# A change to a kernel

A Trainium2 kernel in raw Bass. Each change is traced through the code before it is run; then its result is given, and at the end why.

## The inputs

The reference program's inputs, by name, type and shape:

~~~text
x: float32 [8, 112, 256]
ctx_1024: float32 [8, 375, 256]
condB_tau: float32 [8]
fside_BxS2_0: float32 [8, 375]
condB_pt: float32 [8]
_lenS2: int32 [8]
L0_xcond_Wq: float32 [256, 256]
L0_xcond_bq: float32 [256]
L0_xcond_Wk: float32 [256, 256]
L0_xcond_bk: float32 [256]
L0_xcond_Wv: float32 [256, 256]
L0_xcond_bv: float32 [256]
L0_xcond_Wo: float32 [256, 256]
L0_xcond_bo: float32 [256]
L0_ffn_w1: float32 [1024, 256]
L0_ffn_conv_w: float32 [1024, 1, 3]
L0_ffn_conv_b: float32 [1024]
L0_ffn_w2: float32 [256, 1024]
L1_xcond_W_a: float32 [256, 256]
L1_xcond_W_c: float32 [256, 512]
L1_ffn_W1: float32 [8, 256, 1024]
L1_ffn_b1: float32 [8, 1024]
L1_ffn_W2: float32 [8, 1024, 256]
L1_ffn_b2: float32 [8, 256]
L1_ffn_Wr: float32 [256, 8]
L1_ffn_br: float32 [8]
~~~

## The kernel

This version passes the check below. Parts that the changes do not touch are left out, as marked.

~~~python
import concourse.bass as bass
from concourse import mybir
from contextlib import ExitStack, nullcontext
def pixart_block(nc, A, out):
    fp32 = mybir.dt.float32
    bf16 = mybir.dt.bfloat16
    i32 = mybir.dt.int32
    ALU = mybir.AluOpType
    ACT = mybir.ActivationFunctionType
    X = mybir.AxisListType.X
    B, T, D = A["x"].shape
    L = A["ctx_1024"].shape[1]
    NH, DK = 16, 16
    KT = 3
    LT = L // KT
    DC = D // 128
# ... lines 17 to 23 stand in the diff
    FB = F1 + D
# ... lines 25 to 31 left out
    MAGIC = 12582912.0
# ... lines 33 to 35 left out
    with ctx:
        def sb(name, shape, dt=fp32):
            return ctx.enter_context(nc.sbuf_tensor(name, shape, dt))
        def sem(name):
            return ctx.enter_context(nc.semaphore(name))
        def dram(name, shape, dt=fp32):
            return nc.dram_tensor(name, shape, dt).ap()
# ... lines 43 to 52 left out
        EW = DC * F1 + M1 * D
        W = sb("W", [128, NE, EW])
# ... lines 55 to 64 left out
        pexp = [carve(KT * HG * T).rearrange("p (k n) -> p k n", k=KT) for _ in range(2)]
        vaug = [carve(KT * NH * 32).rearrange("p (k h c) -> p k h c", k=KT, h=NH) for _ in range(2)]
# ... lines 67 to 79 stand in the diff
        WvT = sb("WvT", [128, DC, D])
# ... lines 81 to 97 stand in the diff
        expo = sb("expo", [128, 1])
# ... lines 99 to 108 left out
        def hb(rows, *dims, dt=fp32):
            n = 1
            for d in dims:
                n *= d
            words = n if dt == fp32 else (n + 1) // 2
            a = used[0]
            used[0] += words
            assert used[0] <= HOLD, used[0]
            v = hold[0:rows, a:a + words]
            if dt != fp32:
                v = v.bitcast(dt)
            if len(dims) == 2:
                v = v.rearrange("p (a b) -> p a b", a=dims[0])
# ... lines 122 to 128 stand in the diff
        qr = hb(128, DC, T)
# ... lines 130 to 136 left out
        xn = hb(T, D)
# ... lines 138 to 146 stand in the diff
        zero = hb(128, D + 1)
# ... lines 148 to 154 left out
        tT = hb(128, DC, T)
# ... lines 156 to 179 left out
        oh, m_d3, m_e3, base = (hb(T, B, NE) for _ in range(4))
# ... lines 181 to 188 left out
        tid = hb(128, 4).bitcast(i32)
# ... lines 190 to 196 stand in the diff
        nm = sb("nm", [T, 3, NH], bf16)
        nmT = sb("nmT", [3 * NH, T], bf16)
        bst = sb("bst", [T, 4, 6])
        mv = sb("mv", [T, 4, 2])
# ... lines 201 to 208 stand in the diff
        ps = ctx.enter_context(nc.psum_tensor("ps", [128, 8, 512], fp32))
        pS = [ps[:, i, :] for i in range(3)]
        pU = ps[:, 3, :]
        pO = ps[:, 4, :]
        pAB = ps[:, 5:7, :]
        pC = ps[:, 7, :]
# ... lines 215 to 217 left out
        alT_sb = sem("alT_sb")
# ... lines 219 to 250 stand in the diff
        dve_step = sem("dve_step")
# ... lines 252 to 267 left out
        idents = sem("idents")
# ... lines 269 to 293 left out
        ones_made = sem("ones_made")
# ... lines 295 to 303 left out
        q_written = sem("q_written")
# ... lines 305 to 310 stand in the diff
        sc_ps = sem("sc_ps")
# ... lines 312 to 314 left out
        t_ps = sem("t_ps")
# ... lines 316 to 326 stand in the diff
        prep_ps = sem("prep_ps")
# ... lines 328 to 363 left out
        def batch(f):
            def stage(b, *part):
                if 0 <= b < B:
                    f(b, *part)
            return stage
# ... lines 369 to 382 stand in the diff
                    rows(b)
            @batch
            def p_stackk(b):
# ... lines 386 to 395 left out
                sp.dma_start(kst[b % 2][KS:KD], d_delta[b].unsqueeze(1).to_broadcast([3, NH, L])).then_inc(kst_loaded, 16)
# ... lines 397 to 412 left out
            def u_cx(b):
                if b >= 1:
                    sp.wait_ge(c_ps, b)
                sp.dma_start(cx_t[:, :, :], A["ctx_1024"][b].rearrange("(k p) d -> p k d", p=LT)).then_inc(cxt_loaded, 16)
            @batch
            def u_mask(b):
# ... lines 419 to 423 left out
                sp.dma_start(msk[:, :, :], d_mask[b].partition_broadcast(T).rearrange("t (k l) -> t k l", k=3)).then_inc(msk_loaded, 16)
# ... lines 425 to 439 left out
            def w_eb(b):
                if b == 0:
# ... lines 442 to 444 left out
                    sp.wait_ge(filled, 4)
# ... lines 446 to 466 stand in the diff
                a_stack(i)
# ... lines 468 to 493 left out
        def _(pe):
            def mm(o, l, r, start, stop):
                return pe.matmul(o, lhsT=l, rhs=r, start=start, stop=stop, skip_group_check=True)
# ... lines 497 to 593 stand in the diff
                    for k in range(DC):
                        last = mm(pAB[:, 1, D + T * m:D + T * m + T], WqT[:, k, m, :], xn0T[:, k, :], k == 0, k == DC - 1)
                last.then_inc(q_ps, 1)
            @batch
            def a_scores(b, h):
# ... lines 599 to 601 left out
                if b >= 1 and h < 3:
                    pe.wait_ge(exp_done, KT * NG * b - 2 + h)
                if h >= 3:
                    pe.wait_ge(mx_done, NH * b + h - 2)
                mm(pS[h % 3][0:T, 0:L], qst[b % 2][0:KD, h, :], kst[b % 2][0:KD, h, :], True, True).then_inc(s_ps, 1)
            @batch
            def a_max(b):
# ... lines 609 to 611 left out
                tr(pOb[0:3 * NH, 0:T], nm[:, :, :].rearrange("p t h -> p (t h)"), idb).then_inc(nmT_ps, 1)
            @batch
            def a_scoresT(b, g):
                if g == 0:
                    pe.wait_ge(nm_loaded, 16 * (b + 1))
                for t in range(KT):
                    n = KT * g + t
                    if n >= 3:
                        pe.wait_ge(exp_done, KT * NG * b + n - 2)
# ... lines 621 to 625 left out
            def a_pv(b, g):
# ... lines 627 to 629 left out
                pe.wait_ge(exp_done, KT * NG * b + KT * (g + 1))
                for t in range(KT):
                    for j in range(HG):
                        last = mm(pO[32 * j:32 * j + 32, T * g:T * g + T], vaug[b % 2][0:LT, t, HG * g + j, :],
                                  pexp[g % 2][0:LT, t, T * j:T * j + T], t == 0, t == KT - 1)
                last.then_inc(pv_ps, 1)
# ... lines 636 to 643 stand in the diff
                    last = tr(pC[0:T, 128 * g:128 * g + 128], osb[:, T * g:T * g + T], idf)
# ... lines 645 to 658 left out
            def t_xqT(b):
                pe.wait_ge(xq_ready, b + 1)
                for k in range(DC):
                    tr(pCb[:, T * k:T * k + T], xq[:, 128 * k:128 * k + 128], idb)
# ... lines 663 to 668 stand in the diff
                for m in range(M0 // 2):
# ... lines 670 to 674 left out
            def t_amcT(b):
                pe.wait_ge(amc_ready, b + 1)
                tr(pC[0:T, 0:128], amc[:, :], idf).then_inc(amcT_ps, 1)
            @batch
            def t_dg2(b):
                pe.wait_ge(dg2_ready, b + 1)
                mm(pC[:, 128:128 + T], onesf[0:T, :], dg[:, :], True, True).then_inc(dg2_ps, 1)
# ... lines 682 to 688 left out
            def u_xn2T(b):
# ... lines 690 to 694 left out
                for k in range(DC):
                    last = tr(pU[:, T * k:T * k + T], xm[:, 128 * k:128 * k + 128], idf)
# ... lines 697 to 704 stand in the diff
                        last = mm(pU[:, T * m:T * m + T], Wa[:, k, 128 * m:128 * m + 128], xn2T[:, k, :], k == 0, k == DC - 1)
                last.then_inc(t_ps, 1)
            @batch
# ... lines 708 to 714 stand in the diff
                pe.wait_ge(al_ready, b + 1)
                for t in range(KT):
# ... lines 717 to 734 left out
            def u_router(b):
# ... lines 736 to 741 left out
                for k in range(DC):
                    last = mm(pU[0:T, 256:256 + NE], cT[:, k, :], Wr[:, k, :], k == 0, k == DC - 1)
# ... lines 744 to 752 stand in the diff
# ... lines 753 to 764 left out
# ... lines 765 to 771 stand in the diff
                u_alT(i - 3)
# ... lines 773 to 779 stand in the diff
# ... lines 780 to 788 left out
# ... lines 789 to 798 stand in the diff
            mm(pC[0:T, 0:B * NE], tri[0:T, 0:T], ohb.rearrange("t b e -> t (b e)"), True, False)
# ... lines 800 to 862 left out
        def _(act):
            def copy(dst, src):
                return act.activation(dst, src, ACT.Copy)
            def load_expert(e):
                act.dma_start(W[:, e, 0:DC * F1].rearrange("p (k f) -> p k f", k=DC),
# ... lines 868 to 919 stand in the diff
# ... lines 920 to 930 left out
# ... lines 931 to 940 stand in the diff
            @batch
            def p_kf(b):
                if b == 0:
                    act.wait_ge(bk4_made, 1)
# ... lines 945 to 953 left out
                copy(kt3[:, :, 0, :], kf).then_inc(kh_made, 1)
            @batch
            def p_km(b):
                act.wait_ge(kr_made, b + 1)
                copy(kt3[:, :, 1, :], kr).then_inc(km_made, 1)
# ... lines 959 to 971 left out
            def p_qh(b):
# ... lines 973 to 975 left out
                copy(qt3[:, :, 0, :], qf[:, :, :]).then_inc(qh_made, 1)
            @batch
            def p_qm(b):
                act.wait_ge(qr_made, b + 1)
                copy(qt3[:, :, 1, :], qr[:, :, :]).then_inc(qm_made, 1)
            @batch
            def a_exp(b, g):
                for t in range(KT):
                    n = KT * g + t
                    act.wait_ge(st_ps, KT * NG * b + n + 1)
                    if b >= 1 or g >= 2:
                        act.wait_ge(pv_ps, NG * b + g - 1)
                    act.activation(pexp[g % 2][0:LT, t, :], pS[n % 3][0:LT, 0:HG * T], ACT.Exp).then_inc(exp_done, 1)
            @batch
            def t_osb(b):
# ... lines 991 to 993 left out
                copy(osb[:, :], pO[:, 0:HG * T]).then_inc(o_evac, 1)
            @batch
            def t_onT(b):
# ... lines 997 to 999 left out
                copy(onT[:, :, :], pC[:, 0:DC * T].rearrange("p (k t) -> p k t", k=DC)).then_inc(onT_sb, 1)
            @batch
            def t_xqT(b):
# ... lines 1003 to 1007 left out
                copy(xqT[:, :, :], pCb[:, 0:DC * T].rearrange("p (k t) -> p k t", k=DC))
# ... lines 1009 to 1016 stand in the diff
                for m in range(half * M0 // 2, (half + 1) * M0 // 2):
                    last = act.activation(yc[:, m, :], hs[:, m, 1:1 + T], ACT.Identity, bias=cb[:, m:m + 1], scale=cw[:, m, 1:2])
                last.then_inc(yc_done, 1)
            @batch
            def t_tanh(b, half):
                act.wait_ge(y_ready, 2 * b + half + 1)
# ... lines 1023 to 1027 left out
            def u_xn2T(b):
# ... lines 1029 to 1031 left out
                copy(xn2T[:, :, :], pU[:, 0:DC * T].rearrange("p (k t) -> p k t", k=DC)).then_inc(xn2T_sb, 1)
            @batch
            def u_t(b):
                act.wait_ge(t_ps, b + 1)
                if b >= 1:
                    act.wait_ge(sc_ps, b)
                copy(tT[:, :, :], pU[:, 0:DC * T].rearrange("p (k t) -> p k t", k=DC)).then_inc(t_sb, 1)
            @batch
            def u_e(b):
# ... lines 1041 to 1043 left out
                act.activation(al[:, :], scr, ACT.Exp, bias=tiny[:, 8:9], accum_out=tiny[:, 9:10]).then_inc(e_ready, 1)
            @batch
            def u_alT(b):
# ... lines 1047 to 1049 left out
                copy(alT[:, :, :], pU[0:LT, 0:KT * T].rearrange("p (k t) -> p k t", k=KT)).then_inc(alT_sb, 1)
            @batch
            def u_c(b):
# ... lines 1053 to 1055 left out
                copy(cT[:, :, :], pU[:, 0:DC * T].rearrange("p (k t) -> p k t", k=DC)).then_inc(c_sb, 1)
            @batch
            def u_thx(b):
# ... lines 1059 to 1061 left out
                act.activation(thx[:, :], pU[0:T, 0:D], ACT.Tanh).then_inc(thx_ready, 1)
            @batch
            def u_router(b):
                act.wait_ge(xn3T_ps, b + 1)
# ... lines 1066 to 1078 stand in the diff
                u_e(i - 3)
# ... lines 1080 to 1091 left out
# ... lines 1092 to 1103 stand in the diff
            act.wait_ge(sel_ready, 1)
            total = blocks(act)
            for j in range(NB):
                with filled_block(act, total, j):
                    for n in range(2):
# ... lines 1109 to 1111 left out
                        act.activation(hx[:, j % 2, 512 * n:512 * n + 512], ps[:, 2 * (j % 2) + n, :], ACT.Gelu)\
# ... lines 1113 to 1120 stand in the diff
            pool.memset(expo[:, :], -0.5).then_inc(ones_made, 1)
# ... lines 1122 to 1131 stand in the diff
            def w_fill(b, n):
# ... lines 1133 to 1147 left out
            def w_eb(b, n):
                if b == 0:
# ... lines 1150 to 1152 left out
                    if n == 1:
                        pool.wait_ge(eb_step, 1)
                        pool.tensor_tensor(ebn, ebn, eb3[:, 0, :], ALU.subtract).then_inc(eb_step, 1)
# ... lines 1156 to 1158 left out
                    if n == 3:
                        pool.wait_ge(eb_step, 3)
                        pool.tensor_tensor(eb3[:, 2, :], ebn, eb3[:, 1, :], ALU.subtract).then_inc(eb_made, 1)
# ... lines 1162 to 1243 left out
        def _(dve):
            steps = [0]
            def step(ins):
                steps[0] += 1
                ins.then_inc(dve_step, 1)
                dve.wait_ge(dve_step, steps[0])
            def tt(o, a, b, op):
                return dve.tensor_tensor(o, a, b, op)
            def ts(o, a, s1, s2, op0, op1):
                return dve.tensor_scalar(o, a, s1, s2, op0, op1)
            dve.wait_ge(prep_loaded, 16)
            step(ts(prep8[:, 2, :], prep8[:, 0, :], 0.25, None, ALU.mult, ALU.bypass))
            step(dve.tensor_copy(prepb[:, 0, :], prep8[:, 2, :]))
# ... lines 1257 to 1268 stand in the diff
                    dve.wait_ge(win_loaded, 32)
# ... lines 1270 to 1278 left out
                    tt(prep8[:, 2, :], prep8[:, 2, :], prep8[:, 2, :], ALU.mult).then_inc(mask_made, 1)
            @batch
            def w_sum(b, i):
                if b == 0 and i < 2:
# ... lines 1283 to 1296 stand in the diff
                if b == 0:
                    if part == 0:
# ... lines 1299 to 1307 stand in the diff
                ts(ve[:, which:which + 1], mv[:, which, 1:2], EPS, None, ALU.add, ALU.bypass).then_inc(ln_in[which], 1)
# ... lines 1309 to 1319 left out
                ln(x0[b % 2][:, :], 0, b, xn0[:, :]).then_inc(xn0_ready, 1)
# ... lines 1321 to 1328 stand in the diff
                    last = ts(qf[:, m, :], pAB[:, 1, D + T * m:D + T * m + T], bq[:, m:m + 1], tau[:, b:b + 1],
# ... lines 1330 to 1332 left out
            def a_max(b, h):
                dve.wait_ge(s_ps, NH * b + h + 1)
                dve.tensor_reduce(mx[:, h:h + 1], pS[h % 3][0:T, 0:L], X, ALU.max).then_inc(mx_done, 1)
            @batch
            def a_neg(b):
# ... lines 1338 to 1343 left out
                tt(nm[:, 2, :], nr[:, :], nm[:, 1, :], ALU.subtract).then_inc(nm_ready, 1)
# ... lines 1345 to 1352 left out
            def t_norm(b):
                dve.wait_ge(oT_ps, b + 1)
                heads = pC[0:T, :].rearrange("t (h c) -> t h c", h=NH)
                dve.reciprocal(rs[:, :], heads[:, :, DK:DK + 1].rearrange("t h o -> t (h o)")).then_inc(recip_done, 1)
# ... lines 1357 to 1359 left out
                tt(on[:, :].rearrange("t (h d) -> t h d", h=NH), heads[:, :, 0:DK],
                   rs[:, :].unsqueeze(2).to_broadcast([T, NH, DK]), ALU.mult).then_inc(on_ready, 1)
# ... lines 1362 to 1367 left out
            def t_x1(b):
                dve.wait_ge(oproj_ps, b + 1)
                dve.wait_ge(x0b_ready, b + 1)
                tt(x1[:, :], pC[0:T, 0:D], x0b[b % 2][:, :], ALU.add).then_inc(x1_done, 1)
                dve.wait_ge(x1_done, b + 1)
                ln_stats(x1[:, :], 1)
# ... lines 1374 to 1380 stand in the diff
                step(dve.tensor_reduce(tiny[:, 4:5], xn[:, :], X, ALU.max, apply_absolute_value=True))
# ... lines 1382 to 1386 left out
                ts(dg[:, :], idf[0:T, 0:T], tiny[:, 1:2], None, ALU.mult, ALU.bypass).then_inc(xq_ready, 1)
            @batch
            def t_h(b, half):
                dve.wait_ge(xqT_sb, b + 1)
                dve.wait_ge(h_ps, 2 * b + half + 1)
# ... lines 1392 to 1394 left out
                tt(hs[:, m0:m0 + M0 // 2, 1:1 + T], pC[:, 0:M0 // 2 * T].rearrange("p (m t) -> p m t", t=T),
                   stB[:, :].unsqueeze(1).to_broadcast([128, M0 // 2, T]), ALU.mult).then_inc(h_evac, 1)
            @batch
            def t_conv(b, half):
                dve.wait_ge(h_evac, 2 * b + half + 1)
                dve.wait_ge(yc_done, 2 * b + half + 1)
# ... lines 1401 to 1410 left out
            def t_silu(b, half):
                dve.wait_ge(th_ready, 2 * b + half + 1)
# ... lines 1413 to 1452 left out
            def u_sc(b):
                dve.wait_ge(sc_ps, b + 1)
# ... lines 1455 to 1460 left out
                ts(tiny[:, 8:9], tiny[:, 6:7], -1.0, None, ALU.mult, ALU.bypass).then_inc(sc_done, 1)
# ... lines 1462 to 1477 left out
            def u_lg(b):
                dve.wait_ge(r_ps, b + 1)
                tt(lgall[:, b, :], pU[0:T, 256:256 + NE], br_b[:, :], ALU.add).then_inc(lg_ready, 1)
            for i in range(-1, B + 3):
                t_x2(i - 3)
# ... lines 1483 to 1489 stand in the diff
                t_x1(i - 2)
# ... lines 1491 to 1498 left out
                u_al(i - 3)
# ... lines 1500 to 1506 stand in the diff
                    a_max(i - 1, n)
# ... lines 1508 to 1561 left out
            dve.tensor_copy(selx, sel.unsqueeze(2).to_broadcast([3 * NE, NB, 128])).then_inc(sel_ready, 1)
            def e_xT(j):
# ... lines 1564 to 1566 left out
                dve.tensor_copy(xsT[:, j % 2], pC[:, 0:D].rearrange("p (k t) -> p k t", k=DC)).then_inc(xT_sb, 1)
# ... lines 1568 to 1578 left out
            def e_y(j):
# ... lines 1580 to 1582 left out
                dve.scalar_tensor_tensor(ysb[:, j % 2, :], pO[:, 0:D], xsb[:, j % 4, XW - 2:XW - 1], xsb[:, j % 4, D:2 * D],
                                         ALU.mult, ALU.add).then_inc(y_sb, 1)
# ... lines 1585 to 1588 left out
            for j in range(NB):
# ... lines 1590 to 1592 left out
                with filled_block(dve, total, j):
# ... lines 1594 to 1603 stand in the diff
    from concourse import mybir as _mybir
    from concourse.bass_utils import run_bass_kernel_spmd as _run
    nc = _bacc.Bacc("TRN2", target_bir_lowering=False, num_devices=1)
    arrays, aps = {}, {}
    for name in _INS:
# ... lines 1609 to 1614 stand in the diff
    return r.results[0]["out_x"]
~~~

## The check

Each version is built for the chip and then run in the instruction-level simulator with its race detector on. The run must end, and the outputs must be finite and agree with the reference within bounds. A version can fail by a data race, a semaphore race, a deadlock, NaN or inf, wrong values, a read of memory that it has not written, or a refusal by the build. The simulator fills memory that was never written with NaN and refuses most reads of bytes that still belong to an earlier tile.

## Change 1, to the kernel above

~~~diff
--- before.py
+++ after.py
@@ -17,7 +17,7 @@
     HM = NH // DC
     HG = 4
     NG = NH // HG
-    F0 = A["L0_ffn_w1"].shape[0]
+    F0 = A["w1T"].shape[1] // DC
     M0 = F0 // 128
     NE, _, F1 = A["L1_ffn_W1"].shape
     M1 = F1 // 128
@@ -67,13 +67,8 @@
         kf = carve(DC * L).rearrange("p (m l) -> p m l", m=DC)
         kr = carve(DC * L).rearrange("p (m l) -> p m l", m=DC)
         kt3 = carve(3 * DC * L // 2).bitcast(bf16).rearrange("p (m t l) -> p m t l", t=3, m=DC)
-        st3 = W[:, NE - 1, :]
-        nat_qkv = st3[:, 0:3 * 512].rearrange("p (w m d) -> p w m d", w=3, m=DC)
-        nat_o = st3[:, 1536:2048].rearrange("p (m d) -> p m d", m=DC)
-        nat_c = st3[:, 2048:3072].rearrange("p (m d) -> p m d", m=DC)
         nat_f = [W[:, 2, i * 2048:(i + 1) * 2048] for i in range(2)]
         qw_a = [W[:, 1, i * 2048:(i + 1) * 2048] for i in range(2)]
-        qw_b = [W[:, 0, i * 1024:(i + 1) * 1024].bitcast(bf16) for i in range(2)]
         eb3 = W[0:NE, 0, 2048:2048 + 3 * FB // 2].bitcast(bf16).rearrange("e (t f) -> e t f", t=3)
         WqT = sb("WqT", [128, DC, DC, 128])
         WkT = sb("WkT", [128, DC, DC, 128])
@@ -81,17 +76,21 @@
         WoT = sb("WoT", [128, DC, D])
         WcT = sb("WcT", [128, 2 * DC, D])
         Wa = sb("Wa", [128, DC, D])
-        Wr = sb("Wr", [128, DC, NE])
         w1T = sb("w1T", [128, DC, F0], bf16)
         w2T = sb("w2T", [128, M0, D], bf16)
-        bq = sb("bq", [128, DC])
+        C_ID, C_BQ, C_BK, C_BV, C_CW, C_CB, C_WR, C_TAU, C_BO, C_BR, C_END = CONST_COLS
+        consts = sb("consts", [128, C_END])
+        idf = consts[:, C_ID:C_BQ]
+        bq = consts[:, C_BQ:C_BK]
+        bk = consts[:, C_BK:C_BV]
+        bv = consts[:, C_BV:C_CW]
+        cw = consts[:, C_CW:C_CB].rearrange("p (m j) -> p m j", j=3)
+        cb = consts[:, C_CB:C_WR]
+        Wr = consts[:, C_WR:C_TAU].rearrange("p (k e) -> p k e", e=NE)
+        tau = consts[:, C_TAU:C_BO]
+        bo_b = consts[0:T, C_BO:C_BR]
+        br_b = consts[0:T, C_BR:C_END]
         bk4 = sb("bk4", [128, DC])
-        bv = sb("bv", [128, DC])
-        bo_b = sb("bo_b", [T, D])
-        br_b = sb("br_b", [T, NE])
-        cw = sb("cw", [128, M0, 3])
-        cb = sb("cb", [128, M0])
-        idf = sb("idf", [128, 128])
         idb = sb("idb", [128, 128], bf16)
         onesf = sb("onesf", [128, 128])
         onesb = sb("onesb", [128, 128], bf16)
@@ -122,7 +121,6 @@
             if len(dims) == 3:
                 v = v.rearrange("p (a b c) -> p a b c", a=dims[0], b=dims[1])
             return v
-        cx = hb(LT, KT, D)
         xn0 = hb(T, D)
         xn0T = hb(128, DC, T)
         qf = hb(128, DC, T)
@@ -138,9 +136,9 @@
         xq = hb(T, D, dt=bf16)
         xqT = hb(128, DC, T, dt=bf16)
         amc = hb(128, T)
-        cxT = [None] * 3
-        for n in range(3):
-            cxT[(B + n) % 3] = hb(128, DC, L)
+        cxT = [None] * 4
+        for n in range(4):
+            cxT[(B + n) % 4] = hb(128, DC, L)
         FREE = used[0] - DC * L
         cx_t = hb(LT, KT, D)
         x2 = hb(T, D)
@@ -190,7 +188,6 @@
         selx = w1T[0:3 * NE, :, :].rearrange("p k f -> p (k f)")[:, 0:NB * 128].rearrange("p (j c) -> p j c", j=NB)
         ebt = w2T[0:3 * NE, :, :].rearrange("p m d -> p (m d)")[:, 0:FB]
         lgall = sb("lgall", [T, B, NE])
-        tau = sb("tau", [128, B])
         mx = sb("mx", [T, NH])
         rs = sb("rs", [T, NH])
         nr = sb("nr", [T, NH])
@@ -201,8 +198,6 @@
         ve = sb("ve", [T, 4])
         rstd = sb("rstd", [T, 4])
         tiny = sb("tiny", [T, 16])
-        brow = kf[0:1].rearrange("o m l -> o (m l)")[:, 0:2 * D].rearrange("o (w d) -> o w d", w=2)
-        bperm = kr[0:1].rearrange("o m l -> o (m l)")[:, 0:2 * D].rearrange("o (w d) -> o w d", w=2)
         mi = sb("mi", [T, B], i32)
         m_g = sb("m_g", [T, 8, B])
         tri = sb("tri", [T, T], bf16)[:, :]
@@ -219,32 +214,27 @@
         al_ready = sem("al_ready")
         amcT_ps = sem("amcT_ps")
         amc_ready = sem("amc_ready")
-        bias_loaded = sem("bias_loaded")
         qr_made = sem("qr_made")
         qm_made = sem("qm_made")
         qh_made = sem("qh_made")
         bo_made = sem("bo_made")
         wscl_made = sem("wscl_made")
         win_loaded = sem("win_loaded")
-        tr_w = sem("tr_w")
-        qkvT_sb = sem("qkvT_sb")
-        qkv_loaded = sem("qkv_loaded")
         mask_written = sem("mask_written")
         mask_made = sem("mask_made")
         f_loaded = sem("f_loaded")
         eb_step = sem("eb_step")
         delta_written = sem("delta_written")
         delta_made = sem("delta_made")
-        co_loaded = sem("co_loaded")
         bk4_made = sem("bk4_made")
-        bperm_made = sem("bperm_made")
         c_ps = sem("c_ps")
         c_sb = sem("c_sb")
         cnt_ps = sem("cnt_ps")
         const_loaded = sem("const_loaded")
-        cxT_ps = sem("cxT_ps")
-        cxT_sb = sem("cxT_sb")
-        cx_loaded = sem("cx_loaded")
+        cxT_loaded = [sem(f"cxT_loaded{i}") for i in range(4)]
+        wk_loaded = sem("wk_loaded")
+        wqv_loaded = sem("wqv_loaded")
+        wlate_loaded = sem("wlate_loaded")
         cxt_loaded = sem("cxt_loaded")
         dg2_ps = sem("dg2_ps")
         dg2_ready = sem("dg2_ready")
@@ -305,6 +295,7 @@
         qst_loaded = sem("qst_loaded")
         qt3_ready = sem("qt3_ready")
         quant = sem("quant")
+        qclip = sem("qclip")
         r_ps = sem("r_ps")
         s_ps = sem("s_ps")
         sc_done = sem("sc_done")
@@ -316,11 +307,9 @@
         t_sb = sem("t_sb")
         th_ready = sem("th_ready")
         thx_ready = sem("thx_ready")
-        tr_qkv = sem("tr_qkv")
         filled = sem("filled")
         v_evac = sem("v_evac")
         v_ps = sem("v_ps")
-        w_evac = sem("w_evac")
         w_loaded = sem("w_loaded")
         wc_ps = sem("wc_ps")
         wsum_made = sem("wsum_made")
@@ -369,14 +358,17 @@
         @block.sync
         def _(sp):
             def rows(b):
-                if b >= 1:
-                    sp.wait_ge(cxT_ps, b)
-                sp.dma_start(cx[:, :, :], A["ctx_1024"][b].rearrange("(k p) d -> p k d", p=LT)).then_inc(cx_loaded, 16)
                 if b >= 2:
                     sp.wait_ge(x0b_ready, b - 1)
                 if b >= 1:
                     sp.wait_ge(xn0_ready, b)
                 sp.dma_start(x0[b % 2][:, :], A["x"][b]).then_inc(x_loaded, 16)
+            @batch
+            def p_ctx(b):
+                if b >= 4:
+                    sp.wait_ge(v_ps, b - 3)
+                    sp.wait_ge(sc_ps, b - 3)
+                sp.dma_start(cxT[b % 4][:, :, :], A["ctxT"][b]).then_inc(cxT_loaded[b % 4], 16)
             @batch
             def p_rows(b):
                 if b > 0:
@@ -446,21 +438,23 @@
                     n = NB * XW // (D + 1)
                     sp.dma_start(d_xs.rearrange("(p j) w -> p (j w)", p=128).rearrange("p (n w) -> p n w", n=n),
                                  zero.unsqueeze(1).to_broadcast([128, n, D + 1])).then_inc(zeroed, 16)
+            rows(0)
+            p_ctx(0)
+            sp.dma_start(WkT[:, :, :, :], A["WkT"]).then_inc(wk_loaded, 16)
             sp.dma_start(prep8[:, 0, :], A["fside_BxS2_0"]).then_inc(prep_loaded, 16)
-            for i, n in ((1, "Wk"), (0, "Wq"), (2, "Wv")):
-                sp.dma_start(nat_qkv[:, i], A[f"L0_xcond_{n}"].rearrange("(m p) d -> p m d", p=128)).then_inc(qkv_loaded, 16)
-            rows(0)
             sp.dma_start(prepc[:, 0:1], A["condB_pt"].unsqueeze(1)).then_inc(win_loaded, 16)
             sp.dma_start(prepi[:, :], A["_lenS2"].unsqueeze(1)).then_inc(win_loaded, 16)
-            sp.dma_start(nat_f[0].rearrange("p (m d) -> p m d", m=M0), A["L0_ffn_w1"].rearrange("(m p) d -> p m d", p=128)).then_inc(f_loaded, 16)
-            sp.dma_start(nat_f[1].rearrange("p (m d) -> p m d", m=DC), A["L0_ffn_w2"].rearrange("(m p) d -> p m d", p=128)).then_inc(f_loaded, 16)
-            sp.dma_start(nat_o, A["L0_xcond_Wo"].rearrange("(m p) d -> p m d", p=128)).then_inc(co_loaded, 16)
-            sp.dma_start(nat_c, A["L1_xcond_W_c"].rearrange("(m p) d -> p m d", p=128)).then_inc(co_loaded, 16)
+            for i, n in enumerate(("w1T", "w2T")):
+                sp.dma_start(nat_f[i], A[n]).then_inc(f_loaded, 16)
             sp.wait_ge(delta_made, 1)
             sp.dma_start(d_delta, prepb[:, :, :]).then_inc(delta_written, 16)
             sp.wait_ge(delta_written, 16)
             sp.wait_ge(filled, 2)
             for i in range(-1, B + 3):
+                if i < 2:
+                    p_ctx(i + 2)
+                if i >= 3:
+                    p_ctx(i + 1)
                 w_eb(i)
                 p_rows(i + 2)
                 u_mask(i - 1)
@@ -497,97 +491,49 @@
             def tr(o, i, ident):
                 n = i.shape[0]
                 return pe.transpose(o, i, ident[0:n, 0:n])
-            pe.wait_ge(idents, 1)
-            pe.wait_ge(qkv_loaded, 16 * 3)
-            for w in (1, 0, 2):
-                for m in range(DC):
-                    for k in range(DC):
-                        a = (k * DC + m) * 128
-                        last = tr(ps[:, w, a:a + 128], nat_qkv[:, w, m, k * 128:k * 128 + 128], idf)
-                last.then_inc(tr_qkv, 1)
-            pe.wait_ge(bperm_made, 1)
-            for w in range(2):
-                for m in range(DC):
-                    last = mm(pO[:, 2 * w + m:2 * w + m + 1], bperm[0:1, w, 128 * m:128 * m + 128], onesf[0:1, 0:1],
-                              True, True)
-            last.then_inc(prep_ps, 1)
             @batch
             def w_sum(b):
                 if b == 0:
+                    pe.wait_ge(ones_made, 1)
                     pe.wait_ge(wsum_made, 2)
                     mm(pU[:, 0:2], onesf[:, :], wsum[:, :], True, True).then_inc(prep_ps, 1)
             @batch
             def w_bo(b):
                 if b == 0:
-                    pe.wait_ge(const_loaded, 16 * 8)
-                    pe.wait_ge(w_evac, 7)
+                    pe.wait_ge(wlate_loaded, 16 * 3)
                     for k in range(DC):
                         last = mm(pU[0:T, 0:D], bv[:, k:k + 1].to_broadcast([128, T]), WoT[:, k, :], k == 0, k == DC - 1)
                     last.then_inc(prep_ps, 1)
             @batch
-            def w_tr(b, n):
-                if b == 0:
-                    bank = (pC, pU)[n % 2]
-                    bankb = bank.bitcast(bf16)
-                    if n == 0:
-                        pe.wait_ge(co_loaded, 32)
-                    if n == 1:
-                        pe.wait_ge(wscl_made, 1)
-                    if n >= 2:
-                        pe.wait_ge(w_evac, n - 1)
-                    if n == 3:
-                        pe.wait_ge(quant, 1)
-                    if n == 5:
-                        pe.wait_ge(quant, 2)
-                    for m in range(DC):
-                        if n < 2:
-                            for k in range(2):
-                                last = tr(bank[:, k * D + m * 128:k * D + m * 128 + 128],
-                                          nat_c[:, m, (2 * n + k) * 128:(2 * n + k) * 128 + 128], idf)
-                        elif n == 2:
-                            for k in range(DC):
-                                last = tr(bank[:, k * D + m * 128:k * D + m * 128 + 128], nat_o[:, m, k * 128:k * 128 + 128], idf)
-                        elif n < 5:
-                            for t in range(m * M0 // 2, (m + 1) * M0 // 2):
-                                a = t * D + (n - 3) * 128
-                                last = tr(bankb[:, t * 128:t * 128 + 128], qw_b[0][:, a:a + 128], idb)
-                        else:
-                            for t in range(4):
-                                a = m * F0 + (4 * (n - 5) + t) * 128
-                                last = tr(bankb[:, t * D + m * 128:t * D + m * 128 + 128], qw_b[1][:, a:a + 128], idb)
-                    last.then_inc(tr_w, 1)
-            @batch
             def p_cxT(b):
                 if b == 0:
-                    pe.wait_ge(qkvT_sb, 3)
-                    pe.wait_ge(bk4_made, 1)
-                pe.wait_ge(cx_loaded, 16 * (b + 1))
+                    pe.wait_ge(const_loaded, 16)
                 if b >= 1:
                     pe.wait_ge(q_evac, b)
                 if b >= 1:
                     pe.wait_ge(v_evac, b)
-                for k in range(DC):
-                    for t in range(KT):
-                        last = tr(pAB[:, k, LT * t:LT * t + LT], cx[:, t, 128 * k:128 * k + 128], idf)
-                last.then_inc(cxT_ps, 1)
                 pe.wait_ge(xn0_ready, b + 1)
                 for k in range(DC):
                     last = tr(pAB[:, k, 384:384 + T], xn0[:, 128 * k:128 * k + 128], idf)
                 last.then_inc(xn0T_ps, 1)
             @batch
             def p_k(b):
-                pe.wait_ge(cxT_sb, b + 1)
+                if b == 0:
+                    pe.wait_ge(wk_loaded, 16)
+                pe.wait_ge(cxT_loaded[b % 4], 16 * (b // 4 + 1))
                 pe.wait_ge(xn0T_sb, b + 1)
                 for m in range(DC):
                     for k in range(DC):
-                        last = mm(pAB[:, m, 0:L], WkT[:, k, m, :], cxT[b % 3][:, k, :], k == 0, k == DC - 1)
+                        last = mm(pAB[:, m, 0:L], WkT[:, k, m, :], cxT[b % 4][:, k, :], k == 0, k == DC - 1)
                 last.then_inc(k_ps, 1)
             @batch
             def p_vq(b):
+                if b == 0:
+                    pe.wait_ge(wqv_loaded, 32)
                 pe.wait_ge(k_evac, b + 1)
                 for t in range(KT):
                     for k in range(DC):
-                        last = mm(pAB[0:LT, t // 2, (t % 2) * D:(t % 2) * D + D], cxT[b % 3][:, k, LT * t:LT * t + LT],
+                        last = mm(pAB[0:LT, t // 2, (t % 2) * D:(t % 2) * D + D], cxT[b % 4][:, k, LT * t:LT * t + LT],
                                   WvT[:, k, :], k == 0, k == DC - 1)
                 last.then_inc(v_ps, 1)
                 for m in range(DC):
@@ -636,8 +582,6 @@
             @batch
             def t_oT(b):
                 pe.wait_ge(o_evac, b + 1)
-                if b == 0:
-                    pe.wait_ge(w_evac, 7)
                 if b >= 1:
                     pe.wait_ge(x2_ready, b)
                 for g in range(NG):
@@ -663,6 +607,8 @@
                 mm(pC[:, 128:128 + T], onesf[0:T, :], dg[:, :], True, True).then_inc(xqT_ps, 1)
             @batch
             def t_h(b, half):
+                if b == 0 and half == 0:
+                    pe.wait_ge(quant, 2)
                 pe.wait_ge(xqT_sb, b + 1)
                 if b >= 1 or half:
                     pe.wait_ge(h_evac, 2 * b + half)
@@ -697,8 +643,6 @@
                 last.then_inc(xn2T_ps, 1)
             @batch
             def u_t(b):
-                if b == 0:
-                    pe.wait_ge(const_loaded, 16 * 8)
                 pe.wait_ge(xn2T_sb, b + 1)
                 for m in range(DC):
                     for k in range(DC):
@@ -708,7 +652,7 @@
             def u_sc(b):
                 pe.wait_ge(t_sb, b + 1)
                 for k in range(DC):
-                    last = mm(pU[0:T, 0:L], tT[:, k, :], cxT[b % 3][:, k, :], k == 0, k == DC - 1)
+                    last = mm(pU[0:T, 0:L], tT[:, k, :], cxT[b % 4][:, k, :], k == 0, k == DC - 1)
                 last.then_inc(sc_ps, 1)
             @batch
             def u_alT(b):
@@ -744,9 +688,7 @@
                 last.then_inc(r_ps, 1)
             for i in range(-1, B + 3):
                 t_down(i - 3)
-                w_tr(i - 1, 5)
                 a_scoresT(i - 2, 3)
-                w_tr(i - 1, 6)
                 p_cxT(i)
                 a_pv(i - 2, 2)
                 u_xn2T(i - 3)
@@ -765,7 +707,6 @@
                 w_sum(i)
                 for n in range(4, 8):
                     a_scores(i - 1, n)
-                w_tr(i, 0)
                 p_vq(i)
                 a_scores(i - 1, 8)
                 t_xqT(i - 2)
@@ -773,7 +714,6 @@
                 a_scores(i - 1, 9)
                 a_scores(i - 1, 10)
                 t_h(i - 2, 0)
-                w_tr(i, 1)
                 for n in range(11, 14):
                     a_scores(i - 1, n)
                 t_h(i - 2, 1)
@@ -789,10 +729,7 @@
                 a_scoresT(i - 1, 2)
                 t_dg2(i - 2)
                 a_pv(i - 1, 1)
-                w_tr(i, 2)
                 u_router(i - 3)
-                w_tr(i, 3)
-                w_tr(i, 4)
             pe.wait_ge(filled, 1)
             pe.wait_ge(m_oh, 1)
             pe.wait_ge(x2_ready, B)
@@ -868,52 +805,30 @@
                               A["L1_ffn_W1"][e].rearrange("(k p) f -> p k f", p=128)).then_inc(w_loaded, 16)
                 act.dma_start(W[:, e, DC * F1:EW].rearrange("p (m d) -> p m d", m=M1),
                               A["L1_ffn_W2"][e].rearrange("(m p) d -> p m d", p=128)).then_inc(w_loaded, 16)
+            act.dma_start(consts[:, :], A["consts"]).then_inc(const_loaded, 16)
             for i, (n, cols) in enumerate((("L1_ffn_b1", slice(0, F1)), ("L1_ffn_b2", slice(F1, FB)))):
                 act.dma_start(ebn[:, cols], A[n]).then_inc(eb_loaded, 16)
-            act.dma_start(brow[0:1, 0], A["L0_xcond_bq"].unsqueeze(0)).then_inc(bias_loaded, 16)
-            act.dma_start(brow[0:1, 1], A["L0_xcond_bk"].unsqueeze(0)).then_inc(bias_loaded, 16)
-            for n, (w, dst) in enumerate(((1, WkT), (0, WqT))):
-                act.wait_ge(tr_qkv, n + 1)
-                for k in range(DC):
-                    last = copy(dst[:, k, :, :].rearrange("p m (d h) -> p m d h", h=HM),
-                                ps[:, w, k * D:k * D + D].rearrange("p (m h d) -> p m d h", m=DC, h=HM))
-                last.then_inc(qkvT_sb, 1)
-            act.wait_ge(tr_qkv, 3)
-            copy(WvT[:, :, :].rearrange("p k d -> p (k d)"), ps[:, 2, :]).then_inc(qkvT_sb, 1)
-            act.dma_start(tau[:, :], A["condB_tau"].partition_broadcast(128)).then_inc(const_loaded, 16)
-            act.dma_start(bv[:, :], A["L0_xcond_bv"].rearrange("(k p) -> p k", p=128),
-                          allow_slow_non_contiguous=True).then_inc(const_loaded, 16)
-            act.dma_start(bo_b[:, :], A["L0_xcond_bo"].partition_broadcast(T)).then_inc(const_loaded, 16)
-            act.dma_start(br_b[:, :], A["L1_ffn_br"].partition_broadcast(T)).then_inc(const_loaded, 16)
-            act.dma_start(cw[:, :, :], A["L0_ffn_conv_w"].rearrange("(m p) o j -> p m (o j)", p=128)).then_inc(const_loaded, 16)
-            act.dma_start(cb[:, :], A["L0_ffn_conv_b"].rearrange("(m p) -> p m", p=128),
-                          allow_slow_non_contiguous=True).then_inc(const_loaded, 16)
-            act.dma_start(Wa[:, :, :], A["L1_xcond_W_a"].rearrange("(m p) d -> p m d", p=128)).then_inc(const_loaded, 16)
-            act.dma_start(Wr[:, :, :], A["L1_ffn_Wr"].rearrange("(m p) d -> p m d", p=128)).then_inc(const_loaded, 16)
+            act.dma_start(WqT[:, :, :, :], A["WqT"]).then_inc(wqv_loaded, 16)
+            act.dma_start(WvT[:, :, :], A["WvT"]).then_inc(wqv_loaded, 16)
+            act.dma_start(WoT[:, :, :], A["WoT"]).then_inc(wlate_loaded, 16)
+            act.dma_start(WcT[:, :, :], A["WcT"]).then_inc(wlate_loaded, 16)
+            act.dma_start(Wa[:, :, :], A["L1_xcond_W_a"].rearrange("(m p) d -> p m d", p=128)).then_inc(wlate_loaded, 16)
             @batch
             def w_gauss(b):
                 if b == 0:
                     act.wait_ge(mask_made, 1)
                     act.activation(prep8[:, 5, :], prep8[:, 2, :], ACT.Exp, scale=-1.0 / 128.0).then_inc(gauss_made, 1)
             @batch
-            def w_sb(b, n):
-                if b == 0:
-                    act.wait_ge(tr_w, n + 1)
-                    bank = (pC, pU)[n % 2]
-                    if n < 2:
-                        dst = WcT[:, 2 * n:2 * n + 2, :].rearrange("p k d -> p (k d)")
-                    elif n == 2:
-                        dst = WoT[:, :, :].rearrange("p k d -> p (k d)")
-                    elif n < 5:
-                        dst = w1T[:, n - 3, :]
-                    else:
-                        dst = w2T[:, 4 * (n - 5):4 * (n - 5) + 4, :].rearrange("p m d -> p (m d)")
-                    copy(dst, bank if n < 3 else bank.bitcast(bf16)).then_inc(w_evac, 1)
+            def w_cast(b, n):
+                if b == 0:
+                    act.wait_ge(qclip, n + 1)
+                    dst = (w1T[:, :, :].rearrange("p k f -> p (k f)"), w2T[:, :, :].rearrange("p m d -> p (m d)"))[n]
+                    act.activation(dst, qw_a[n], ACT.Copy, bias=-MAGIC).then_inc(quant, 1)
             @batch
             def w_early(b):
                 if b < 3:
                     if b == 0:
-                        act.wait_ge(w_evac, 7)
+                        act.wait_ge(quant, 2)
                         act.wait_ge(eb_written, 16)
                     load_expert(b)
             @batch
@@ -931,10 +846,6 @@
             @batch
             def p_cxT(b):
                 act.wait_ge(xn0T_ps, b + 1)
-                if b >= 3:
-                    act.wait_ge(v_ps, b - 2)
-                    act.wait_ge(sc_ps, b - 2)
-                copy(cxT[b % 3][:, :, :], pAB[:, :, 0:L]).then_inc(cxT_sb, 1)
                 if b >= 1:
                     act.wait_ge(q_ps, b)
                 copy(xn0T[:, :, :], pAB[:, :, 384:384 + T]).then_inc(xn0T_sb, 1)
@@ -1009,8 +920,6 @@
                 copy(stB[:, :], pC[:, 128:128 + T]).then_inc(xqT_sb, 1)
             @batch
             def t_center(b, half):
-                if b == 0 and half == 0:
-                    act.wait_ge(const_loaded, 16 * 8)
                 act.wait_ge(h_evac, 2 * b + half + 1)
                 if b >= 1:
                     act.wait_ge(g_made, 2 * b)
@@ -1066,13 +975,11 @@
                 copy(cT[:, :, :], pU[:, 0:DC * T].rearrange("p (k t) -> p k t", k=DC)).then_inc(xn3T_sb, 1)
             for i in range(-1, B + 3):
                 t_osb(i - 2)
-                w_sb(i - 1, 2)
+                w_cast(i - 1, 0)
                 u_t(i - 3)
                 t_onT(i - 2)
-                for n in range(3, 6):
-                    w_sb(i - 1, n)
                 w_last(i - 3)
-                w_sb(i - 1, 6)
+                w_cast(i - 1, 1)
                 w_early(i - 2)
                 w_late(i - 2)
                 p_cxT(i)
@@ -1092,12 +999,10 @@
                 a_exp(i - 1, 1)
                 p_v(i)
                 p_qh(i)
-                w_sb(i, 0)
                 u_router(i - 3)
                 p_qm(i)
                 a_exp(i - 1, 2)
                 a_exp(i - 1, 3)
-                w_sb(i, 1)
                 u_xn2T(i - 2)
             act.wait_ge(m_d, 1)
             act.activation(m_e3, m_d3, ACT.Exp).then_inc(m_e, 1)
@@ -1113,8 +1018,6 @@
                            .then_inc(gelu_done, 1)
         @block.gpsimd
         def _(pool):
-            pool.memset(idf[:, :], 0.0)
-            pool.memset(idb[:, :], 0.0)
             pool.memset(onesf[:, :], 1.0)
             pool.memset(onesb[:, :], 1.0)
             pool.memset(tri, 1.0)
@@ -1122,10 +1025,6 @@
             pool.iota(prep8[:, 1, :], [[1, L]], base=0, channel_multiplier=0, allow_small_or_imprecise_dtypes=True)\
                 .then_inc(iota_made, 1)
             pool.wait_ge(ones_made, 1)
-            for m in (idf, idb):
-                last = pool.affine_select(out=m[:, :], in_=m[:, :], compare_op=ALU.not_equal, fill=1.0, base=0,
-                                          pattern=[[-1, 128]], channel_multiplier=1)
-            last.then_inc(idents, 1)
             pool.affine_select(out=tri, in_=tri, compare_op=ALU.is_gt, fill=0.0, base=0,
                                pattern=[[1, T]], channel_multiplier=-1).then_inc(filled, 1)
             @batch
@@ -1257,12 +1156,9 @@
             step(tt(prep8[:, 2, :], prep8[:, 2, :], prepb[:, 0, :], ALU.subtract))
             step(dve.tensor_copy(prepb[:, 1, :], prep8[:, 2, :]))
             tt(prepb[:, 2, :], prep8[:, 2, :], prepb[:, 1, :], ALU.subtract).then_inc(delta_made, 1)
-            dve.wait_ge(bias_loaded, 32)
-            dve.tensor_copy(bperm[0:1, :, :].rearrange("o w (m d h) -> o (w m) d h", m=DC, h=HM),
-                            brow[0:1, :, :].rearrange("o w (m h d) -> o (w m) d h", m=DC, h=HM)).then_inc(bperm_made, 1)
-            dve.wait_ge(prep_ps, 1)
-            dve.tensor_copy(bq[:, :], pO[:, 0:2])
-            ts(bk4[:, :], pO[:, 2:4], 0.25, None, ALU.mult, ALU.bypass).then_inc(bk4_made, 1)
+            dve.wait_ge(const_loaded, 16)
+            dve.tensor_copy(idb[:, :], idf).then_inc(idents, 1)
+            ts(bk4[:, :], bk, 0.25, None, ALU.mult, ALU.bypass).then_inc(bk4_made, 1)
             @batch
             def w_mask(b):
                 if b == 0:
@@ -1283,14 +1179,13 @@
                     dve.wait_ge(f_loaded, 32)
                     dve.tensor_reduce(wsum[:, i:i + 1], nat_f[i], X, ALU.add, apply_absolute_value=True).then_inc(wsum_made, 1)
                 if b == 0 and i == 2:
-                    dve.wait_ge(prep_ps, 2)
+                    dve.wait_ge(prep_ps, 1)
                     step(ts(wscl[:, 0, :], pU[:, 0:2], 1.0 / (F0 * D), 1e-5, ALU.mult, ALU.max))
                     dve.reciprocal(wscl[:, 1, :], wscl[:, 0, :]).then_inc(wscl_made, 1)
             @batch
             def w_bo(b):
                 if b == 0:
-                    dve.wait_ge(const_loaded, 16 * 8)
-                    dve.wait_ge(prep_ps, 3)
+                    dve.wait_ge(prep_ps, 2)
                     tt(bo_b[:, :], bo_b[:, :], pU[0:T, 0:D], ALU.add).then_inc(bo_made, 1)
             @batch
             def w_quant(b, i, part):
@@ -1299,9 +1194,7 @@
                         dve.wait_ge(wscl_made, 1)
                         step(ts(qw_a[i], nat_f[i], wscl[:, 1, i:i + 1], MAGIC, ALU.mult, ALU.add))
                     if part == 1:
-                        step(ts(qw_a[i], qw_a[i], MAGIC, 1.0, ALU.subtract, ALU.min))
-                    if part == 2:
-                        ts(qw_b[i], qw_a[i], -1.0, None, ALU.max, ALU.bypass).then_inc(quant, 1)
+                        ts(qw_a[i], qw_a[i], MAGIC + 1.0, MAGIC - 1.0, ALU.min, ALU.max).then_inc(qclip, 1)
             def ln_stats(x, which):
                 step(dve.bn_stats(bst[:, which, :], x))
                 step(dve.bn_aggr(mv[:, which, :], bst[:, which, :]))
@@ -1321,8 +1214,6 @@
             @batch
             def p_q(b):
                 dve.wait_ge(q_ps, b + 1)
-                if b == 0:
-                    dve.wait_ge(const_loaded, 16 * 8)
                 if b >= 1:
                     dve.wait_ge(qr_made, b)
                 for m in range(DC):
@@ -1374,7 +1265,6 @@
             @batch
             def t_xq(b):
                 if b == 0:
-                    dve.wait_ge(w_evac, 7)
                     dve.memset(hs[:, :, 0:1], 0.0)
                     dve.memset(hs[:, :, T + 1:T + 2], 0.0)
                 step(ln(x1[:, :], 1, b, xn[:, :]))
@@ -1483,7 +1373,6 @@
                 u_stats(i - 3)
                 u_ln(i - 3)
                 t_norm(i - 2)
-                w_quant(i - 1, 1, 2)
                 u_sc(i - 3)
                 for n in range(0, 3):
                     a_max(i - 1, n)
@@ -1500,7 +1389,6 @@
                 for n in range(6, 10):
                     a_max(i - 1, n)
                 w_quant(i, 0, 1)
-                w_quant(i, 0, 2)
                 a_max(i - 1, 10)
                 t_h(i - 2, 0)
                 for n in range(11, 14):
@@ -1594,10 +1482,8 @@
                     e_tokens(j)
                     e_hT(j)
                     e_y(j)
-_INS = ['x', 'ctx_1024', 'condB_tau', 'fside_BxS2_0', 'condB_pt', '_lenS2', 'L0_xcond_Wq', 'L0_xcond_bq', 'L0_xcond_Wk',
-        'L0_xcond_bk', 'L0_xcond_Wv', 'L0_xcond_bv', 'L0_xcond_Wo', 'L0_xcond_bo', 'L0_ffn_w1', 'L0_ffn_conv_w',
-        'L0_ffn_conv_b', 'L0_ffn_w2', 'L1_xcond_W_a', 'L1_xcond_W_c', 'L1_ffn_W1', 'L1_ffn_b1', 'L1_ffn_W2', 'L1_ffn_b2',
-        'L1_ffn_Wr', 'L1_ffn_br']
+CONST_COLS = (0, 128, 130, 132, 134, 158, 166, 182, 190, 446, 454)
+_INS = ['x', 'ctx_1024', 'fside_BxS2_0', 'condB_pt', '_lenS2', 'L1_xcond_W_a', 'L1_ffn_W1', 'L1_ffn_b1', 'L1_ffn_W2', 'L1_ffn_b2']
 def kernel(**inputs):
     import numpy as _np
     import concourse.bacc as _bacc
@@ -1609,6 +1495,25 @@
         a = _np.ascontiguousarray(inputs[name])
         arrays[f"in_{name}"] = a
         aps[name] = nc.dram_tensor(f"in_{name}", a.shape, _mybir.dt.from_np(a.dtype), kind="ExternalInput").ap()
+    f = {n: _np.asarray(a) for n, a in inputs.items()}
+    def heads(a):
+        return a.reshape(2, 8, 16, -1).transpose(0, 2, 1, 3).reshape(256, -1)
+    def chunks(a):
+        return a.reshape(-1, 128, a.shape[-1]).transpose(1, 0, 2)
+    cols = [_np.eye(128, dtype=_np.float32), chunks(heads(f["L0_xcond_bq"])), chunks(heads(f["L0_xcond_bk"])),
+            chunks(f["L0_xcond_bv"].reshape(-1, 1)), chunks(f["L0_ffn_conv_w"].reshape(1024, 3)),
+            chunks(f["L0_ffn_conv_b"].reshape(-1, 1)), chunks(f["L1_ffn_Wr"]), _np.tile(f["condB_tau"], (128, 1)),
+            _np.tile(f["L0_xcond_bo"], (128, 1)), _np.tile(f["L1_ffn_br"], (128, 1))]
+    laid = {"consts": _np.concatenate([c.reshape(128, -1) for c in cols], axis=1),
+            "WqT": chunks(heads(f["L0_xcond_Wq"]).T).reshape(128, 2, 2, 128),
+            "WkT": chunks(heads(f["L0_xcond_Wk"]).T).reshape(128, 2, 2, 128),
+            "WvT": chunks(f["L0_xcond_Wv"].T), "WoT": chunks(f["L0_xcond_Wo"].T), "WcT": chunks(f["L1_xcond_W_c"].T),
+            "w1T": chunks(f["L0_ffn_w1"].T).reshape(128, -1), "w2T": chunks(f["L0_ffn_w2"].T).reshape(128, -1),
+            "ctxT": f["ctx_1024"].transpose(0, 2, 1).reshape(8, 2, 128, 375).transpose(0, 2, 1, 3)}
+    for name, a in laid.items():
+        a = _np.ascontiguousarray(a)
+        arrays[f"in_{name}"] = a
+        aps[name] = nc.dram_tensor(f"in_{name}", a.shape, _mybir.dt.from_np(a.dtype), kind="ExternalInput").ap()
     out = nc.dram_tensor("out_x", inputs["x"].shape, _mybir.dt.float32, kind="ExternalOutput").ap()
     pixart_block(nc, aps, out)
     r = _run(nc, [arrays], core_ids=[0])
~~~

### Trace

1. The diff, in order.
- F0 comes from `A["w1T"].shape[1] // DC`.
- The `nat_qkv`, `nat_o`, `nat_c`, `qw_b` views go. The small constant tiles become views of one `consts` tile.
- `cx` leaves the hold area, and cxT grows from 3 to 4 slots.
- Semaphores: `cxT_loaded[4]`, `wk_loaded`, `wqv_loaded`, `wlate_loaded`, `qclip` arrive; `tr_w`, `w_evac`, `cx_loaded` and others go.
- SP gains `p_ctx` and loads host-transposed weights.
- PE loses the weight and context transposes and several waits.
- ACT loses the evacuations and gains `w_cast`.
- Pool no longer builds `idf`/`idb`; DVE copies `idb`.
- `w_quant` ends in one clamp.
- The host lays out `laid`.

2. Host shapes. w1.T is [256,1024]; `chunks` gives [128,2,1024], flat 2048, so F0 = 2048/2 = 1024 and M0 = 8. w2.T gives [128,8,256], flat 2048, matching `w2T` [128,M0,D]. `heads` reorders (m,h,d) to (m,d,h), which is what the removed copy did with `"p m (d h) -> p m d h"`. WqT and WkT become [128,2,2,128]. ctxT[b] is [128,2,375], as is a cxT slot.

3. `consts` columns: eye 128; bq, bk, bv 2 each to 134; cw 24 to 158; cb 8 to 166; Wr 16 to 182; tau 8 to 190; bo 256 to 446; br 8 to 454. All match CONST_COLS. Space: the removed tiles hold 452 words plus 2 for bk, so equal. The hold area changes by 750 − 768 = −18 words.

4. Who orders reads of `consts`? PE waits `const_loaded` 16 in p_cxT(0), before idf, bv and Wr. DVE waits it at its start, before idb, bk4, bq, tau, bo_b and br_b. ACT lost its wait before cw and cb in t_center, but it waits `h_evac`, a DVE increment issued after DVE's wait on `const_loaded`. That gives a semaphore chain.

5. Is `idb` ordered now that `pe.wait_ge(idents, 1)` is gone? DVE writes it before the loop. In t_xqT PE waits `xq_ready`, a later DVE increment, and the Trainium skill calls the VectorE queue strict FIFO. a_max's own wait lies in left-out lines, but the `mx_done` waits in a_scores for heads 3 and up of that batch also follow the copy. For `onesf`, w_sum gains `pe.wait_ge(ones_made, 1)`, and that increment sits on a Pool memset after the onesf one.

6. cxT slots. The waits for p_ctx(4) are `v_ps` ≥ 1 and `sc_ps` ≥ 1, so batch 0's p_k, p_vq and u_sc have finished with slot 0. For p_ctx(7) the counts are 4 and 4, meaning batch 3. The reader waits `cxT_loaded[b % 4]` at 16*(b//4+1): batch 0 at 16, batch 4 at 32, batch 7 at 32 on slot 3. A slot's second load cannot be issued before its first was consumed, so no two loads share a count in flight. The placement loop puts slot (8+3)%4 = 3 last, which is batch 7's slot, as FREE expects; the old code put slot 1 = 7%3 last. The later overlays inside FREE are left out.

7. Can SP block on p_ctx? The loop issues p_ctx(1), (2), (3) at i = −1, 0, 1; then i = 3 issues 4, and so on to i = 6 issuing 7. At i = 3 SP waits for u_sc(0), which PE runs in its own trip 3. The old SP blocked in the same trip at p_rows(5) on `cxT_ps` 5, which is p_cxT(4) in PE's trip 4. So PE reached beyond u_sc(0) without any later SP work of trip 3. At i = 6 the wait is new, because p_rows(8) is empty, but u_sc(3) has the same place in trip 6 and the per-batch pattern is the same. No cycle appears in the printed lines.

8. pAB. p_cxT(b) now writes only columns 384 to 447, after `q_evac` b and `v_evac` b. p_k writes 0 to 374 of the same banks only after `xn0T_sb` b+1, the ACT copy's completion. The transposes are not accumulated into, so p_k's start flags clear no live partial sum.

9. pU. w_sum writes columns 0:2; DVE reads them at `prep_ps` 1 under `step`. PE's next writer, w_bo, lost `w_evac` 7 and waits only `wlate_loaded` 48. Can it overtake the DVE read? The old count of 7 was met after w_tr(0,6), just before p_cxT(1), so w_bo sits after that point in PE's order. In trip 1 ACT runs w_cast(0,1) before p_cxT(1); w_cast waits `qclip` 2, which follows `wscl_made`, which follows the pU read. PE's p_k(1) waits `xn0T_sb` 2 from that ACT copy, and PE's a_scores(0,3) waits `mx_done`, also after the read. The exact place of w_bo is left out, so a small doubt stays. The `prep_ps` counts shift evenly: the bias step is gone, sum is 1, bo is 2.

10. Quantizing. `qw_a` = w*s + MAGIC; the clamp to MAGIC ± 1 uses 12582913 and 12582911, both exact in fp32 where the spacing is 1. ACT Copy adds bias −MAGIC as an immediate; the skill's ScalarE page gives out = func(scale*in + bias). The result is −1, 0 or 1, exact in bf16, as before. Clamping before subtracting is equivalent.

11. `qclip` and `quant`. DVE issues w_quant(0,1) in trip 0, and ACT's w_cast(i−1,0) runs in trip 1. The second clamp came before the old part 2 early in trip 1, so `qclip` 2 arrives with no dependence on later ACT work. t_h(0,0) waits `quant` 2 before using w1T, and w2T is read later on the same PE. w_early waits `quant` 2 and `eb_written`, so W[:,1] has been read by ACT, and W[:,2] by DVE ahead of `qclip`.

12. Other lost `w_evac` waits. t_oT guarded pC, which no weight transpose now uses. t_xq's wait before the hs memset guarded staging areas that no longer exist. WoT, WcT and Wa share `wlate_loaded`; PE waits the full 48 in w_bo, ahead of u_t in trip 3. WqT and WvT share `wqv_loaded`, waited at 32 in p_vq(0).

13. Weighing. No printed line gives a failure. The riskiest new access is p_ctx writing a reused cxT slot directly by DMA; `sp.wait_ge(v_ps, b - 3)` and `sp.wait_ge(sc_ps, b - 3)` close it. The residue is w_bo's place on PE and the shifted overlays in the hold area, both in left-out lines. The forecast is a pass.

Verdict before the run: it passes the check (chance of passing: 77 in 100).

### Result

The version passed the check.

## Why change 1 passed

A near version deadlocked:

~~~text
DeadlockException: Deadlock detected!
simulate(): machine quiescent with 51 timeline(s) still parked — deadlock:
  core 0 I-120: parked on SemWait { wait: SyncWait { sync_type: semaphore, id: 190, ant_name: Some("sc_ps"), wait_mode: sem_ge_imm, wait_value: Some(1), wait_reg: None }, receive_overhead_ns: 0 }
  core 0 I-4459: parked on SemWait { wait: SyncWait { sync_type: semaphore, id: 193, ant_name: Some("st_ps"), wait_mode: sem_ge_imm, wait_value: Some(13), wait_reg: None }, receive_overhead_ns: 4 }
[cut]
~~~

From that version to this one (the hunks that bear on the fault; 5 others are left out):

~~~diff
--- before.py
+++ after.py
@@ -137,7 +137,7 @@
         xqT = hb(128, DC, T, dt=bf16)
         amc = hb(128, T)
-        cxT = [None] * 3
-        for n in range(3):
-            cxT[(B + n) % 3] = hb(128, DC, L)
+        cxT = [None] * 4
+        for n in range(4):
+            cxT[(B + n) % 4] = hb(128, DC, L)
         FREE = used[0] - DC * L
         cx_t = hb(LT, KT, D)
@@ -364,8 +364,10 @@
                     sp.wait_ge(xn0_ready, b)
                 sp.dma_start(x0[b % 2][:, :], A["x"][b]).then_inc(x_loaded, 16)
-                if b >= 3:
-                    sp.wait_ge(v_ps, b - 2)
-                    sp.wait_ge(sc_ps, b - 2)
-                sp.dma_start(cxT[b % 3][:, :, :], A["ctxT"][b]).then_inc(cxT_loaded, 16)
+            @batch
+            def p_ctx(b):
+                if b >= 4:
+                    sp.wait_ge(v_ps, b - 3)
+                    sp.wait_ge(sc_ps, b - 3)
+                sp.dma_start(cxT[b % 4][:, :, :], A["ctxT"][b]).then_inc(cxT_loaded[b % 4], 16)
             @batch
             def p_rows(b):
@@ -449,4 +452,8 @@
             sp.wait_ge(filled, 2)
             for i in range(-1, B + 3):
+                if i < 2:
+                    p_ctx(i + 2)
+                if i >= 3:
+                    p_ctx(i + 1)
                 w_eb(i)
                 p_rows(i + 2)
~~~

The riskiest place is SP's blocking wait before a cxT slot is reloaded. `sc_ps` 1 comes from `u_sc(0)`, run in PE trip 3: its PE call is left out, but it needs `u_xn2T(i - 3)` before it, and `u_alT(i - 3)` needs its result.

In the near version the wait stood inside `rows(b)`. `p_rows(i + 2)` reaches batch 3 at i = 1, so `sp.wait_ge(sc_ps, b - 2)` asked for 1 there. SP then issues no `u_mask`, `a_stack` or later work from that trip, and the other engines cannot reach trip 3. The message fits: I-120 is parked on `sc_ps` 1, likely that SP wait. I-4459 is parked on `st_ps` 13, which in `a_exp` is KT*NG*b + n + 1 with b = 1, n = 0, trip 2.

Here four slots let batches 0 to 3 load without that wait. `if i >= 3: p_ctx(i + 1)` first asks for `sc_ps` 1 at i = 3, the trip that produces it. The previous kernel's SP stopped in the same trip for `cxT_ps` 5, so PE's trip 3 did not need SP's later trip-3 work. The last wait, `p_ctx(7)` at i = 6, asks for 4, from `u_sc(3)` in PE trip 6. The rule comes from the code: a wait on an in-order queue must not precede work its producer needs.

On a chip. No chip run of this version is shown, and a pass in the simulator leaves that open.

The trace in hindsight. The forecast was right. Step 7 decided it: its counts for i = 3 and i = 6 recount correctly, and step 6's slot counts (16 for batch 0, 32 for batches 4 and 7) hold. Wrong or unsupported words: step 8's "columns 384 to 447" assumes T = 64, but x is [8, 112, 256], so T = 112; the code gives 384 to 383 + T, that is 384 to 495. Step 12's "staging areas that no longer exist" rests on the left-out place of `hs`, while `nat_f` and `qw_a` remain. Step 12's "ahead of u_t" and step 9 rest on the left-out place of `w_bo`; step 11's second clamp is also inferred. The pass settles, for the checker, the doubts about `w_bo` and the overlays in the hold area.

To carry over. When a prefetch with a slot-reuse wait is moved onto an in-order queue, find the loop trip that produces the awaited count, and check that nothing behind the wait on that queue is needed to reach it.
